# A change to a kernel

A Trainium2 kernel in raw Bass for eight cores. Each change is traced through the code before it is run; then its result is given, and at the end why.

## The inputs

From the reference program:

~~~python
kernel_name = 'mk_macaron_d1_jaxref_1024_bb3f45'
def setup_inputs(seed: int = 0):
    np.random.seed(seed)
    _w = jnp.asarray
    def _L0_attn_setup():
        import jax, jax.numpy as jnp
        import numpy as np
        B, S, E, H = (4, 4096, 1024, 16)
        D = E // H
        def _xavier(key, out_f, in_f):
            lim = float(np.sqrt(6.0 / (in_f + out_f)))
            return jax.random.uniform(key, (out_f, in_f), jnp.float32, -lim, lim)
        def _feature_map(t):
            return jax.nn.elu(t) + 1.0
        key = jax.random.key(seed)
        ks = jax.random.split(key, 9)
        x = jax.random.normal(ks[0], (B, S, E), jnp.float32)
        Wq = _xavier(ks[1], E, E)
        Wk = _xavier(ks[2], E, E)
        Wv = _xavier(ks[3], E, E)
        Wo = _xavier(ks[4], E, E)
        bq = jnp.zeros((E,), jnp.float32)
        bk = jnp.zeros((E,), jnp.float32)
        bv = jnp.zeros((E,), jnp.float32)
        bo = jnp.zeros((E,), jnp.float32)
        return {'x': x, 'Wq': Wq, 'bq': bq, 'Wk': Wk, 'bk': bk, 'Wv': Wv, 'bv': bv, 'Wo': Wo, 'bo': bo}
    _L0_attn_in = _L0_attn_setup()
    def _L0_ffn_setup():
        import jax, jax.numpy as jnp
        import numpy as np
        DIM = 1024
        MOE_HID = 512
        SHARED_HID = 2048
        N_EXPERTS = 16
        TOP_K = 2
        NORM_TOPK_PROB = True
        key = jax.random.key(seed)
        ks = jax.random.split(key, 9)
        s = 0.02
        x = jax.random.normal(ks[0], (2, 1024, DIM), dtype=jnp.float32)
        Wg = jax.random.normal(ks[1], (N_EXPERTS, DIM), dtype=jnp.float32) * s
        We_gate = jax.random.normal(ks[2], (N_EXPERTS, MOE_HID, DIM), dtype=jnp.float32) * s
        We_up = jax.random.normal(ks[3], (N_EXPERTS, MOE_HID, DIM), dtype=jnp.float32) * s
        We_down = jax.random.normal(ks[4], (N_EXPERTS, DIM, MOE_HID), dtype=jnp.float32) * s
        Ws_gate = jax.random.normal(ks[5], (SHARED_HID, DIM), dtype=jnp.float32) * s
        Ws_up = jax.random.normal(ks[6], (SHARED_HID, DIM), dtype=jnp.float32) * s
        Ws_down = jax.random.normal(ks[7], (DIM, SHARED_HID), dtype=jnp.float32) * s
        Wsg = jax.random.normal(ks[8], (1, DIM), dtype=jnp.float32) * s
        return {'x': x, 'Wg': Wg, 'We_gate': We_gate, 'We_up': We_up, 'We_down': We_down, 'Ws_gate': Ws_gate, 'Ws_up': Ws_up, 'Ws_down': Ws_down, 'Wsg': Wsg}
    _L0_ffn_in = _L0_ffn_setup()
    _d = {
        "L0_attn_x": _L0_attn_in["x"],
        "L0_attn_Wq": _L0_attn_in["Wq"],
        "L0_attn_bq": _L0_attn_in["bq"],
        "L0_attn_Wk": _L0_attn_in["Wk"],
        "L0_attn_bk": _L0_attn_in["bk"],
        "L0_attn_Wv": _L0_attn_in["Wv"],
        "L0_attn_bv": _L0_attn_in["bv"],
        "L0_attn_Wo": _L0_attn_in["Wo"],
        "L0_attn_bo": _L0_attn_in["bo"],
        "L0_ffn_Wg": _L0_ffn_in["Wg"],
        "L0_ffn_We_gate": _L0_ffn_in["We_gate"],
        "L0_ffn_We_up": _L0_ffn_in["We_up"],
        "L0_ffn_We_down": _L0_ffn_in["We_down"],
        "L0_ffn_Ws_gate": _L0_ffn_in["Ws_gate"],
        "L0_ffn_Ws_up": _L0_ffn_in["Ws_up"],
        "L0_ffn_Ws_down": _L0_ffn_in["Ws_down"],
        "L0_ffn_Wsg": _L0_ffn_in["Wsg"],
    }
    _x0 = _d["L0_attn_x"]
    _d["L0_attn_x"] = jax.random.normal(jax.random.fold_in(jax.random.key(seed), 1), (8, 2048, 1024), dtype=_x0.dtype)
    del _x0
    return _d
~~~

## The kernel

This version passes the check below. Parts that the changes do not touch are left out, as marked.

~~~python
import numpy as np
from contextlib import ExitStack
import concourse.bass as bass
import concourse.mybir as mybir
from concourse.bass_utils import run_bass_kernel_spmd
F32 = mybir.dt.float32
BF16 = mybir.dt.bfloat16
I32 = mybir.dt.int32
AF = mybir.ActivationFunctionType
ALU = mybir.AluOpType
AX = mybir.AxisListType
D = 1024
T = 2048
KC = D // 128
NCH = T // 128
HID = 512
NEXP = 16
# ... lines 18 to 20 left out
LANES = 3
STEPS = 16
NSLOT = LANES * STEPS
NROW = NSLOT * 128
# ... lines 25 to 37 stand in the diff
    Wq_d = nc.dram_tensor("Wq_d", [128, KC * D], F32, kind="ExternalInput")
    Wk_d = nc.dram_tensor("Wk_d", [128, KC * D], F32, kind="ExternalInput")
    Wv_d = nc.dram_tensor("Wv_d", [128, KC * D], F32, kind="ExternalInput")
    Wo_d = nc.dram_tensor("Wo_d", [128, KC * D], F32, kind="ExternalInput")
    bq_d = nc.dram_tensor("bq_d", [128, KC], F32, kind="ExternalInput")
    bk_d = nc.dram_tensor("bk_d", [1, D], F32, kind="ExternalInput")
    bv_d = nc.dram_tensor("bv_d", [1, D], F32, kind="ExternalInput")
    bo_d = nc.dram_tensor("bo_d", [1, D], F32, kind="ExternalInput")
    wg_d = nc.dram_tensor("wg_d", [128, KC * 17], F32, kind="ExternalInput")
    WgA = nc.dram_tensor("WgA", [NEXP * 128, 4096], F32, kind="ExternalInput")
    WuA = nc.dram_tensor("WuA", [NEXP * 128, 4096], F32, kind="ExternalInput")
    WdA = nc.dram_tensor("WdA", [NEXP * 128, 4096], F32, kind="ExternalInput")
# ... lines 50 to 56 stand in the diff
    R1 = 16512
    R2 = R1 + 65536
    W3 = R2 + 32768
    SS = W3 + 73728
    WK = SS + 16384
    def at(name, off, shape, dtype=F32):
        return nc.alloc_sbuf_tensor_at(name, shape, dtype, offset=off)
    hsh = at("hsh", R1, [128, 16, T], BF16)
    xnTa = at("xnTa", R1, [128, KC, T], BF16)
    xn_tok = at("xn_tok", R1 + 32768, [128, NCH, D], BF16)
# ... lines 67 to 69 left out
    wgt = [at(f"wgt{l}", W3 + 24576 * l, [128, 4096], BF16) for l in range(LANES)]
    wup = [at(f"wup{l}", W3 + 24576 * l + 8192, [128, 4096], BF16) for l in range(LANES)]
    wdn = [at(f"wdn{l}", W3 + 24576 * l + 16384, [128, 4096], BF16) for l in range(LANES)]
# ... lines 73 to 81 left out
    Qf = [at(f"Qf{i}", W3 + 8192 * i, [128, KC, 512], BF16) for i in range(2)]
    x1r = [at(f"x1r{i}", W3 + 32768 + 4096 * i, [128, D]) for i in range(3)]
    Mw = at("Mw", W3 + 49152, [128, KC, D], BF16)
    KVTbd = at("KVTbd", W3 + 65536, [128, KC, 128], BF16)
    esel = at("esel", W3 + 67584, [16, KC * 128], BF16)
# ... lines 87 to 99 stand in the diff
    oh1 = at("oh1", WK + 3136, [128, 256])
    oh2 = at("oh2", WK + 4160, [128, 256])
    rM = at("rM", WK + 5184, [128, 272], BF16)
    rk = at("rk", WK + 5728, [128, 272])
    rT = at("rT", WK + 6816, [128, 256])
    cmp = at("cmp", WK + 7840, [128, 768])
    m1 = at("m1", WK + 10912, [128, 16])
    m2 = at("m2", WK + 10976, [128, 16])
    mx = at("mx", WK + 11040, [128, 16])
    nb = at("nb", WK + 11104, [128, 16])
    be = at("be", WK + 11168, [128, 16])
    bs = at("bs", WK + 11232, [128, 16])
# ... lines 112 to 117 stand in the diff
    kt = [at(f"kt{i}", WK + 4096 + 2048 * i, [128, 512]) for i in range(2)]
    kr = [at(f"kr{i}", WK + 8192 + 1024 * i, [128, 512], BF16) for i in range(2)]
    ke = [at(f"ke{i}", WK + 10240 + 1024 * i, [128, 512], BF16) for i in range(2)]
    Ksb = [at(f"Ksb{i}", WK + 12288 + 2048 * i, [128, D], BF16) for i in range(2)]
    Vsb = [at(f"Vsb{i}", WK + 16384 + 2048 * i, [128, D], BF16) for i in range(2)]
# ... lines 123 to 125 left out
    CO = WK + 21504
    identb = at("identb", CO, [128, 128], BF16)
# ... lines 128 to 130 left out
    posi = at("posi", CO + 1056, [128, 32], I32)
# ... lines 132 to 134 left out
    iotaB = at("iotaB", CO + 1504, [128, 48])
    iotaP = at("iotaP", CO + 1696, [128, 1])
# ... lines 137 to 141 left out
    sc = at("sc", CO + 2144, [128, 32])
    s2c = at("s2c", CO + 2272, [128, 16])
    mv = at("mv", CO + 2336, [128, NCH, 2])
    ve = at("ve", CO + 2464, [128, NCH])
    rs = at("rs", CO + 2528, [128, NCH])
# ... lines 147 to 152 stand in the diff
        htb = pb[3][:, :].bitcast(BF16)
        def sem(name):
# ... lines 155 to 171 stand in the diff
        s_sg, s_su, s_ssl, s_hs, s_sd = sem("s_sg"), sem("s_su"), sem("s_ssl"), sem("s_hs"), sem("s_sd")
        s_ex, s_scr, s_xa, s_xb, s_x1 = sem("s_ex"), sem("s_scr"), sem("s_xa"), sem("s_xb"), sem("s_x1")
        s_k, s_kt, s_kr, s_kn, s_ke, s_kf = sem("s_k"), sem("s_kt"), sem("s_kr"), sem("s_kn"), sem("s_ke"), sem("s_kf")
        s_v, s_vv, s_kv, s_ka, s_khl = sem("s_v"), sem("s_vv"), sem("s_kv"), sem("s_ka"), sem("s_khl")
        s_ks, s_ksm, s_kvt, s_m, s_ma, s_md = sem("s_ks"), sem("s_ksm"), sem("s_kvt"), sem("s_m"), sem("s_ma"), sem("s_md")
        s_q, s_qr, s_qn, s_qe, s_qf = sem("s_q"), sem("s_qr"), sem("s_qn"), sem("s_qe"), sem("s_qf")
        s_den, s_da, s_rbf, s_r, s_qz = sem("s_den"), sem("s_da"), sem("s_rbf"), sem("s_r"), sem("s_qz")
        s_o, s_xo, s_x2 = sem("s_o"), sem("s_xo"), sem("s_x2")
        block = ctx.enter_context(nc.Block())
        def wait(e, s, v):
            if v > 0:
                e.wait_ge(s, v)
        def half(ap, n):
            return ap[:, n * 512:(n + 1) * 512]
        def ch(c):
            return slice(c * 128, (c + 1) * 128)
        def over_e(tile, ncol, n):
            return bass.AP(tile, 0, [[tile.shape[1], 128], [1, ncol], [0, n]])
        def over_c(tile, n, ncol):
            return bass.AP(tile, 0, [[tile.shape[1], 128], [0, n], [1, ncol]])
# ... lines 192 to 197 stand in the diff
                i = n * 16 + c
                src = xn1[c % 2] if n == 1 else xn_tok[:, c, :]
                e.wait_ge(s_nx, i + 1)
                wait(e, s_xe, i)
                if n == 0 and c == 0:
                    e.wait_ge(s_c, 9)
                if n == 1 and c == 0:
                    e.wait_ge(s_bxe, NSLOT)
# ... lines 206 to 208 left out
            def lg(f, c):
                e.wait_ge(s_xe, LNF[f] * 16 + c + 1)
                if c == 0 and f == 0:
                    e.wait_ge(d_wg, 16)
# ... lines 213 to 218 left out
            def rank(f):
                e.wait_ge(s_rt, f * NRT + 16)
                if f == 1:
                    e.wait_ge(s_x2, 32)
                e.matmul(pb[4][:, 0:272], trib[:, :], rM[:, :], start=True, stop=False)
                for c in range(NCH):
                    m = e.matmul(bass.AP(pb[4], (c + 1) * 16, [[512, 128], [16, 16 - c], [1, 16]]), onesb[:, :],
# ... lines 226 to 231 stand in the diff
                e.wait_ge(d_ss[j % 4], 16 * (f * 4 + j // 4 + 1))
                wait(e, s_ssl, u)
                if u == 64:
                    e.wait_ge(s_da, 4)
                    e.wait_ge(s_qz, 32)
                for kc in range(KC):
                    m = e.matmul(pb[6][:, :], ss[j % 4][:, ch(kc)], xnT[:, kc, t * 512:(t + 1) * 512],
                                 start=(kc == 0), stop=(kc == KC - 1))
                m.then_inc(s_sg, 1)
                wait(e, s_hs, u)
                for kc in range(KC):
                    m = e.matmul(pb[7][:, :], ss[j % 4][:, ch(8 + kc)], xnT[:, kc, t * 512:(t + 1) * 512],
                                 start=(kc == 0), stop=(kc == KC - 1))
# ... lines 245 to 288 stand in the diff
            def hid_t(f, p):
                g = f * NSLOT + p
                e.wait_ge(s_h, g + 1)
                wait(e, s_hte, g)
                if p == 0:
                    e.wait_ge(s_rt, f * NRT + 1)
                for hc in range(4):
# ... lines 296 to 302 stand in the diff
                    gate_up(f, p)
                    if p + 1 < NSLOT:
                        bxt(f, p + 1)
# ... lines 306 to 315 left out
            def sh_down(f, c):
# ... lines 317 to 320 left out
                elif c == 1:
                    e.wait_ge(s_y0, NSLOT * (f + 1))
# ... lines 323 to 519 left out
        def _(e):
            def evac(n, c):
# ... lines 522 to 528 left out
                e.activation(dst[:, :, ch(c)], xtb.rearrange("p (k q) -> p k q", q=128), AF.Copy).then_inc(s_xe, 1)
            def s_silu(f, s):
                u = f * 64 + s
                e.wait_ge(s_sg, u + 1)
                wait(e, s_hs, u)
                e.activation(ssg[:, :], pb[6][:, :], AF.Silu).then_inc(s_ssl, 1)
            def blocks(f):
                for s in range(S_ROUTE[f] + 2, S_PRE[f]):
                    s_silu(f, s)
                e.wait_ge(s_rt, NRT * (f + 1))
                for p in range(-1, NSLOT + 1):
                    g = f * NSLOT + p
                    if 0 <= p < NSLOT:
                        e.wait_ge(s_g, g + 1)
                        wait(e, s_h, g)
# ... lines 544 to 551 stand in the diff
                        wait(e, d_ys[(p - 1) % 2], 16 * (f * 24 + (p - 1) // 2))
                        e.activation(half(ysb[(p - 1) % 2], 0), pb[4][:, :], AF.Copy).then_inc(s_y0, 1)
                    if 0 <= p < NSLOT:
                        for s in range(s_first(f, p), s_first(f, p + 1)):
                            s_silu(f, s)
                wait(e, s_scr, 8 * f)
                e.activation(ex[:, 0:16], dl[:, :], AF.Exp).then_inc(s_ex, 1)
                e.activation(ex[:, 16:32], l16[:, :], AF.Exp, scale=-1.0).then_inc(s_ex, 1)
            def key_map(c):
                for n in range(2):
                    i = 2 * c + n
                    e.wait_ge(s_kt, i + 1)
                    wait(e, s_kf, i - 1)
# ... lines 565 to 569 left out
            def query_map(t, qc):
                q = t * 8 + qc
                if q == 0:
                    e.wait_ge(s_kf, 32)
                    e.wait_ge(s_ke, 32)
                    e.wait_ge(s_nbq, 1)
                e.wait_ge(s_q, q + 1)
                wait(e, s_qf, q - 1)
                e.activation(kr[q % 2][:, :], pb[q % 2][:, :], AF.Relu, bias=bq[:, qc:qc + 1]).then_inc(s_qr, 1)
                wait(e, s_qe, q - 1)
                e.activation(kt[q % 2][:, :], pb[q % 2][:, :], AF.Relu, bias=nbq[:, qc:qc + 1],
                             scale=-1.0).then_inc(s_qn, 1)
                e.wait_ge(s_qn, q + 1)
                e.activation(ke[q % 2][:, :], kt[q % 2][:, :], AF.Exp, scale=-1.0).then_inc(s_qe, 1)
# ... lines 584 to 594 stand in the diff
            for c in range(NCH):
                evac(1, c)
                key_map(c)
# ... lines 598 to 625 left out
        def _(e):
# ... lines 627 to 636 left out
            def norm(n, c, src):
                i = n * 16 + c
                e.wait_ge(s_rs, i + 1)
                if n == 1:
                    if c == 0:
                        e.wait_ge(d_ys[0], 16 * 24)
                        e.wait_ge(d_ys[1], 16 * 24)
# ... lines 644 to 650 left out
                e.tensor_scalar(dst, src[:, :], mv[:, c, 0:1], rs[:, c:c + 1],
                                op0=ALU.subtract, op1=ALU.mult).then_inc(s_nx, 1)
            def s_mul(f, s):
                u = f * 64 + s
                j, t = SUNIT[s]
# ... lines 656 to 662 stand in the diff
            def route(f):
                b = f * NRT
                e.wait_ge(s_lg, f * 16 + 16)
                if f == 1:
# ... lines 667 to 672 left out
                    e.wait_ge(s_ex, 2)
                    e.wait_ge(s_scr, 8)
                    e.wait_ge(d_yg[0], 16 * 11)
# ... lines 676 to 686 stand in the diff
                e.tensor_copy(l16[:, :], bass.AP(rL, 16, [[272, 128], [17, 16]])).then_inc(s_rt, 1)
                e.tensor_reduce(m1[:, :], L3, axis=AX.X, op=ALU.max).then_inc(s_rt, 1)
                e.wait_ge(s_rt, b + 3)
                e.tensor_tensor(v3(rA, 16, 16), L3, over_e(m1, 16, 16), op=ALU.is_equal).then_inc(s_rt, 1)
                e.wait_ge(s_rt, b + 4)
                e.tensor_tensor(v3(rB, 16, 16), v3(rA, 16, 16), over_c(iotaD, 16, 16),
                                op=ALU.mult).then_inc(s_rt, 1)
                e.wait_ge(s_rt, b + 5)
                e.tensor_reduce(mx[:, :], v3(rB, 16, 16), axis=AX.X, op=ALU.max).then_inc(s_rt, 1)
                e.wait_ge(s_rt, b + 6)
                e.tensor_tensor(v3(oh1, 16, 16), v3(rB, 16, 16), over_e(mx, 16, 16),
                                op=ALU.is_equal).then_inc(s_rt, 1)
                e.wait_ge(s_rt, b + 7)
                e.scalar_tensor_tensor(v3(rA, 16, 16), v3(oh1, 16, 16), -BIG, L3,
                                       op0=ALU.mult, op1=ALU.add).then_inc(s_rt, 1)
                s_mul(f, S_ROUTE[f])
                e.wait_ge(s_rt, b + 8)
                e.tensor_reduce(m2[:, :], v3(rA, 16, 16), axis=AX.X, op=ALU.max).then_inc(s_rt, 1)
# ... lines 705 to 723 left out
                e.tensor_tensor(v3(cmp, 16, 16), bass.AP(rk, 256, [[272, 128], [1, 16], [0, 16]]),
                                over_c(iotaJ, 16, 16), op=ALU.is_gt).then_inc(s_rt, 1)
                e.wait_ge(s_rt, b + 18)
                e.tensor_reduce(nb[:, :], v3(cmp, 16, 16), axis=AX.X, op=ALU.add).then_inc(s_rt, 1)
# ... lines 728 to 731 left out
                e.tensor_tensor(bs[:, :], be[:, :], nb[:, :], op=ALU.subtract).then_inc(s_rt, 1)
                e.wait_ge(s_rt, b + 21)
                e.scalar_tensor_tensor(v3(rT, 16, 16), over_c(bs, 16, 16), 128.0,
                                       bass.AP(rk, 0, [[272, 128], [16, 16], [1, 16]]),
                                       op0=ALU.mult, op1=ALU.add).then_inc(s_rt, 1)
                e.wait_ge(s_rt, b + 22)
                e.tensor_tensor(rA[:, :], oh1[:, :], rT[:, :], op=ALU.mult).then_inc(s_rt, 1)
                e.tensor_tensor(rB[:, :], oh2[:, :], rT[:, :], op=ALU.mult).then_inc(s_rt, 1)
                e.wait_ge(s_rt, b + 23)
                e.tensor_reduce(posf[:, 0:16], v3(rA, 16, 16), axis=AX.X, op=ALU.add).then_inc(s_rt, 1)
                e.wait_ge(s_rt, b + 24)
# ... lines 743 to 767 stand in the diff
                    g = f * NSLOT + p
                    if p < NSLOT:
                        e.wait_ge(s_sl, g + 1)
                        e.wait_ge(s_u, g + 1)
                        wait(e, s_ht, g)
                        e.tensor_mul(ht[:, :], sg[:, :], pb[1][:, :]).then_inc(s_h, 1)
                    if p >= 1:
                        e.wait_ge(s_d, 2 * (g - 1) + 2)
                        wait(e, d_ys[(p - 1) % 2], 16 * (f * 24 + (p - 1) // 2))
# ... lines 777 to 784 stand in the diff
                b = 8 * f
                e.wait_ge(s_ex, 2 * f + 2)
                if f:
                    e.wait_ge(s_x1, 32)
                e.tensor_scalar(ex1[:, :], ex[:, :], 1.0, None, op0=ALU.add).then_inc(s_scr, 1)
# ... lines 790 to 792 left out
                e.tensor_scalar(sc[:, :], ex1[:, :], 0.5, None, op0=ALU.mult).then_inc(s_scr, 1)
                e.wait_ge(s_scr, b + 3)
                e.tensor_tensor(s2c[:, :], sc[:, 0:16], ex[:, 0:16], op=ALU.mult).then_inc(s_scr, 5)
                e.wait_ge(s_scr, b + 8)
            def combine_routed(f, c):
                y = f * 32 + 2 * c
                e.wait_ge(d_xr[f][c % 3], 16 * (c // 3 + 1))
                e.wait_ge(d_yg[y % 3], 16 * (y // 3 + 1))
                e.scalar_tensor_tensor(xin[c % 3][:, :], yg[y % 3][:, :], sc[:, c:c + 1], xin[c % 3][:, :],
                                       op0=ALU.mult, op1=ALU.add).then_inc(s_xa, 1)
# ... lines 803 to 959 left out
        def _(e):
# ... lines 961 to 969 left out
            def load_ss(f, j):
                if f == 0 and j >= 4:
                    s = 12 + j - 4 if j < 8 else 4 * (j - 4) + 3
                    e.wait_ge(s_su, s + 1)
                if f == 1 and j < 4:
                    e.wait_ge(s_k, 32)
                if f == 1 and j >= 4:
                    s = 12 + j - 4 if j < 8 else 4 * (j - 4) + 3
                    e.wait_ge(s_su, 64 + s + 1)
                e.dma_start(ss[j % 4][:, :], Ss_d[j, :, :]).then_inc(d_ss[j % 4], 16)
            def fetch(dst, table, b, s):
                e.indirect_dma_start(out=dst[:, :], out_offset=None, in_=table[:, :],
                                     in_offset=bass.IndirectOffsetOnAxis(ap=idx[:, b:b + 1], axis=0),
                                     bounds_check=last_row, oob_is_err=False).then_inc(s, 16)
            def load_gate(f, p):
                l = p % LANES
                if p >= LANES:
                    e.wait_ge(s_g, f * NSLOT + p - LANES + 1)
                fetch(wgt[l], WgA, blk(p), d_gt[l])
            def load_up(f, p):
                l = p % LANES
                if p >= LANES:
                    e.wait_ge(s_u, f * NSLOT + p - LANES + 1)
                fetch(wup[l], WuA, blk(p), d_up[l])
            def load_down(f, p):
                l = p % LANES
# ... lines 996 to 1059 stand in the diff
                        e.dma_start(wsd[:, :], Wsd_d[:, :]).then_inc(d_wsd, 16)
                        if f == 0:
                            e.dma_start(wk.rearrange("p k o -> p (k o)"), Wk_d[:, :]).then_inc(d_wk, 16)
            def gather(f, q):
                y = f * 32 + q
                c, k = q // 2, q % 2
                if q == 0:
                    e.wait_ge(s_d, 2 * NSLOT * (f + 1))
                    e.wait_ge(d_ys[0], 16 * 24 * (f + 1))
                    e.wait_ge(d_ys[1], 16 * 24 * (f + 1))
# ... lines 1070 to 1074 left out
                e.indirect_dma_start(out=yg[y % 3][:, :], out_offset=None, in_=y_d[:, :],
                                     in_offset=bass.IndirectOffsetOnAxis(ap=posi[:, i:i + 1], axis=0)
                                     ).then_inc(d_yg[y % 3], 16)
            e.memset(identb[:, :], 0.0).then_inc(s_c, 1)
            e.memset(onesb[:, :], 1.0).then_inc(s_c, 1)
            e.memset(mhalf[:, :], -0.5).then_inc(s_c, 1)
            e.dma_start(wg.rearrange("p k g -> p (k g)"), wg_d[:, :]).then_inc(d_wg, 16)
            e.wait_ge(s_c, 2)
            e.affine_select(out=identb[:, :], in_=identb[:, :], compare_op=ALU.not_equal, fill=1.0, base=0,
# ... lines 1084 to 1103 stand in the diff
            for q in range(3):
                gather(0, q)
            e.dma_start(wq.rearrange("p k o -> p (k o)"), Wq_d[:, :]).then_inc(d_wq, 16)
            def kacc(c):
# ... lines 1108 to 1110 left out
                else:
                    e.wait_ge(s_ka, c)
                    e.tensor_tensor(Kacc[:, :], Kacc[:, :], Ksb[c % 2][:, :], op=ALU.add).then_inc(s_ka, 1)
# ... lines 1114 to 1130 left out
            e.affine_select(out=bass.AP(esel, 0, [[KC * 128, 16], [128, KC], [64, 2], [1, 64]]),
                            in_=bass.AP(esel, 0, [[KC * 128, 16], [128, KC], [64, 2], [1, 64]]),
                            compare_op=ALU.not_equal, fill=1.0, base=0,
                            pattern=[[-2, KC], [-1, 2], [0, 64]], channel_multiplier=1).then_inc(s_es, 1)
# ... lines 1135 to 1139 left out
            e.tensor_tensor(kslo[:, :], Kacc[:, :], kshi[:, :], op=ALU.subtract).then_inc(s_khl, 1)
            e.wait_ge(s_kv, 16)
            e.memset(ksmat[:, :, :], 0.0).then_inc(s_z0, 1)
            for j in range(4):
                load_ss(1, j)
            def resid_bias(c):
                e.wait_ge(d_x1r[c % 3], 16 * (c // 3 + 1))
                e.tensor_tensor(x1r[c % 3][:, :], x1r[c % 3][:, :], bob[:, :], op=ALU.add).then_inc(s_xo, 1)
            for c in range(3):
                resid_bias(c)
            for c in range(NCH):
# ... lines 1151 to 1186 stand in the diff
                e.dma_start(xin[c][:, :], x_in[c * 128:(c + 1) * 128, :]).then_inc(d_xr[0][c], 16)
            e.dma_start(bkb[:, :], bass.AP(bk_d, 0, [[0, 128], [1, D]])).then_inc(d_bo, 16)
            e.dma_start(bvb[:, :], bass.AP(bv_d, 0, [[0, 128], [1, D]])).then_inc(d_bo, 16)
            e.dma_start(bob[:, :], bass.AP(bo_d, 0, [[0, 128], [1, D]])).then_inc(d_bo, 16)
            for c in range(NCH):
                e.wait_ge(s_x1, 2 * c + 2)
                e.dma_start(x1_d[c * 128:(c + 1) * 128, :], xin[c % 3][:, :]).then_inc(d_xst[c % 3], 16)
                if c + 3 < NCH:
                    e.wait_ge(d_xst[c % 3], 16 * (c // 3 + 1))
                    e.wait_ge(s_nx, 16 + c + 1)
# ... lines 1197 to 1201 left out
            e.wait_ge(s_khl, 2)
            for c in range(3):
                e.dma_start(x1r[c][:, :], x1_d[c * 128:(c + 1) * 128, :]).then_inc(d_x1r[c], 16)
# ... lines 1205 to 1213 stand in the diff
            for i in range(3):
                e.wait_ge(d_x2s[i], 16 * ((18 - i) // 3))
            for c in range(3):
# ... lines 1217 to 1226 left out
def _stage(inputs):
# ... lines 1228 to 1240 left out
    shared = {
# ... lines 1242 to 1270 left out
~~~

## The check

Each version is built for the chip and then run in the instruction-level simulator with its race detector on. The run must end, and the outputs must be finite and agree with the reference within bounds. A version can fail by a data race, a semaphore race, a deadlock, NaN or inf, wrong values, a read of memory that it has not written, or a refusal by the build. The simulator fills memory that was never written with NaN and refuses most reads of bytes that still belong to an earlier tile.

## Change 1, to the kernel above

~~~diff
--- before.py
+++ after.py
@@ -25,13 +25,14 @@
 SKIP = 65536.0
 SUNIT = [(s % 4, s // 4) if s < 16 else (s // 4, s % 4) for s in range(64)]
 S_ROUTE = (12, 3)
-S_PRE = (26, 20)
-S_SLOT = ([3, 2] + [1] * 33 + [0] * 13, [3, 2] + [1] * 39 + [0] * 7)
-NRT = 35
+S_PRE = (20, 13)
+S_SLOT = ([2] * 6 + [1] * 32 + [0] * 10, [2] * 13 + [1] * 25 + [0] * 10)
+NRT = 46
 def s_first(f, p):
     return S_PRE[f] + sum(S_SLOT[f][:p])
 def blk(p):
-    return (p % LANES) * STEPS + p // LANES
+    step = p // LANES
+    return (step, NSLOT - 1 - step, STEPS + step)[p % LANES]
 def build():
     nc = bass.Bass("TRN2", target_bir_lowering=False)
     x_in = nc.dram_tensor("x_in", [T, D], F32, kind="ExternalInput")
@@ -50,7 +51,7 @@
     Ss_d = nc.dram_tensor("Ss_d", [16, 128, 2048], F32, kind="ExternalInput")
     Wsd_d = nc.dram_tensor("Wsd_d", [128, 16 * D], F32, kind="ExternalInput")
     out = nc.dram_tensor("out", [T, D], F32, kind="ExternalOutput")
-    xs_d = nc.dram_tensor("xs_d", [NROW, D], BF16)
+    xn_d = nc.dram_tensor("xn_d", [T, D], BF16)
     y_d = nc.dram_tensor("y_d", [NROW, D], F32)
     x1_d = nc.dram_tensor("x1_d", [T, D], F32)
     x2_d = nc.dram_tensor("x2_d", [T, D], F32)
@@ -87,13 +88,13 @@
     ss = [at(f"ss{i}", SS + 4096 * i, [128, 2048], BF16) for i in range(4)]
     wk = at("wk", SS, [128, KC, D], BF16)
     ysb = [at(f"ysb{i}", WK + 4096 * i, [128, D]) for i in range(2)]
-    hT = [at(f"hT{i}", WK + 8192 + 1024 * i, [128, 512], BF16) for i in range(2)]
-    ht = at("ht", WK + 10240, [128, 512], BF16)
-    sg = at("sg", WK + 11264, [128, 512], BF16)
-    xgT = [at(f"xgT{i}", WK + 12288 + 2048 * i, [128, KC, 128], BF16) for i in range(2)]
-    xg = [at(f"xg{i}", WK + 16384 + 2048 * i, [128, D], BF16) for i in range(2)]
-    ssg = at("ssg", WK + 20480, [128, 512], BF16)
-    zt = at("zt", WK + 16384, [128, D], BF16)
+    hT = at("hT", WK + 8192, [128, 512], BF16)
+    ht = at("ht", WK + 9216, [128, 512], BF16)
+    sg = at("sg", WK + 10240, [128, 512], BF16)
+    xgT = at("xgT", WK + 11264, [128, KC, 128], BF16)
+    xg = [at(f"xg{i}", WK + 13312 + 2048 * i, [128, D], BF16) for i in range(3)]
+    ssg = at("ssg", WK + 19456, [128, 512], BF16)
+    iotaC = at("iotaC", WK + 20992, [128, 32])
     rL = at("rL", WK, [128, 17 * 16])
     rA = at("rA", WK + 1088, [128, 256])
     rB = at("rB", WK + 2112, [128, 256])
@@ -112,6 +113,13 @@
     eb = at("eb", WK + 11296, [128, 48])
     same = at("same", WK + 11488, [128, 48])
     posf = at("posf", WK + 11680, [128, 32])
+    rowf = at("rowf", WK + 11808, [128, 32])
+    blkf = at("blkf", WK + 11936, [128, 32])
+    blki = at("blki", WK + 12064, [128, 32], I32)
+    rowA = at("rowA", W3 + 49152, [128, 32, 128], BF16)
+    blkB = at("blkB", W3 + 57344, [128, 32, 96], BF16)
+    blkE = at("blkE", W3 + 63488, [128, 32, 48], BF16)
+    iotaR = at("iotaR", W3 + 66560, [128, 128])
     xn1 = [at(f"xn1_{i}", WK + 2048 * i, [128, D], BF16) for i in range(2)]
     kshi = at("kshi", WK, [128, D], BF16)
     kslo = at("kslo", WK + 2048, [128, D], BF16)
@@ -147,6 +155,7 @@
     st = [at(f"st{i}", CO + 2592 + 64 * i, [128, 2, 6]) for i in range(2)]
     bq = at("bq", CO + 2720, [128, KC])
     nbq = at("nbq", CO + 2752, [128, KC])
+    tok = at("tok", CO - 256, [128, 48], I32)
     with ExitStack() as ctx:
         pb = [ctx.enter_context(nc.psum_tensor(f"pb{i}", [128, 512], F32)) for i in range(8)]
         xtb = pb[2][:, :].bitcast(BF16)
@@ -155,17 +164,19 @@
             return ctx.enter_context(nc.semaphore(name))
         def sems(name, n):
             return [sem(f"{name}{i}") for i in range(n)]
-        d_wg, d_sc, d_z, d_bq, d_bo = sem("d_wg"), sem("d_sc"), sem("d_z"), sem("d_bq"), sem("d_bo")
+        d_wg, d_bq, d_bo = sem("d_wg"), sem("d_bq"), sem("d_bo")
+        d_xn = sem("d_xn")
         d_ss, d_gt, d_up, d_dn = sems("d_ss", 4), sems("d_gt", 3), sems("d_up", 3), sems("d_dn", 3)
         d_wsd, d_wk, d_wv, d_wq, d_wo = sem("d_wsd"), sem("d_wk"), sem("d_wv"), sem("d_wq"), sem("d_wo")
         d_yg, d_xin = sems("d_yg", 3), sems("d_xin", 6)
         d_xr = [sems("d_xra", 3), sems("d_xrb", 3)]
         d_xst, d_x1r, d_x2s, d_out = sems("d_xst", 3), sems("d_x1r", 3), sems("d_x2s", 3), sems("d_out", 3)
-        d_xg, d_ys = sems("d_xg", 2), sems("d_ys", 2)
-        s_c, s_nbq, s_zt, s_es, s_z0 = sem("s_c"), sem("s_nbq"), sem("s_zt"), sem("s_es"), sem("s_z0")
+        d_xg, d_ys = sems("d_xg", 3), sems("d_ys", 2)
+        s_c, s_nbq, s_es, s_z0 = sem("s_c"), sem("s_nbq"), sem("s_es"), sem("s_z0")
         s_bn, s_mv, s_ve, s_rs = sem("s_bn"), sem("s_mv"), sem("s_ve"), sem("s_rs")
         s_nx, s_xt, s_xe = sem("s_nx"), sem("s_xt"), sem("s_xe")
         s_lg, s_rt, s_rk = sem("s_lg"), sem("s_rt"), sem("s_rk")
+        s_ir, s_bh, s_tk = sem("s_ir"), sem("s_bh"), sem("s_tk")
         s_bx, s_bxe, s_g, s_u, s_sl = sem("s_bx"), sem("s_bxe"), sem("s_g"), sem("s_u"), sem("s_sl")
         s_h, s_ht, s_hte, s_d = sem("s_h"), sem("s_ht"), sem("s_hte"), sem("s_d")
         s_y0, s_y1 = sem("s_y0"), sem("s_y1")
@@ -192,6 +203,10 @@
         def v3(tile, a, b):
             return bass.AP(tile, 0, [[tile.shape[1], 128], [b, a], [1, b]])
         LNF = (0, 2)
+        def landed(f, l, step):
+            if l == 0:
+                return 16 * (f * (STEPS + 1) + step + 2)
+            return 16 * (f * STEPS + step + 1)
         @block.tensor
         def _(e):
             def xt(n, c):
@@ -226,6 +241,12 @@
                                  bass.AP(rM, c * 16, [[272, 128], [0, 16 - c], [1, 16]]),
                                  start=False, stop=(c == NCH - 1))
                 m.then_inc(s_rk, 1)
+            def row_list(f):
+                e.wait_ge(s_rt, f * NRT + 33)
+                e.wait_ge(s_bh, f + 1)
+                for i in range(32):
+                    m = e.matmul(pb[5][:, 0:96], rowA[:, i, :], blkB[:, i, :], start=(i == 0), stop=(i == 31))
+                m.then_inc(s_tk, 1)
             def shared(f, s):
                 u = f * 64 + s
                 j, t = SUNIT[s]
@@ -245,44 +266,44 @@
                 m.then_inc(s_su, 1)
             def bxt(f, p):
                 g = f * NSLOT + p
-                e.wait_ge(d_xg[p % 2], 16 * (f * 24 + p // 2 + 1))
+                e.wait_ge(d_xg[p % 3], 16 * (f * 16 + p // 3 + 1))
                 wait(e, s_bxe, g)
                 if p == 0:
                     e.wait_ge(s_xe, LNF[f] * 16 + 16)
                 for kc in range(KC):
-                    m = e.transpose(xtb[:, ch(kc)], xg[p % 2][:, ch(kc)], identb[:, :])
+                    m = e.transpose(xtb[:, ch(kc)], xg[p % 3][:, ch(kc)], identb[:, :])
                 m.then_inc(s_bx, 1)
             def gate_up(f, p):
                 g = f * NSLOT + p
                 l, step = p % LANES, p // LANES
                 e.wait_ge(s_bxe, g + 1)
-                e.wait_ge(d_gt[l], 16 * (f * STEPS + step + 1))
+                e.wait_ge(d_gt[l], landed(f, l, step))
                 wait(e, s_sl, g)
                 if f and p == 0:
                     e.wait_ge(s_qn, 32)
                 for kc in range(KC):
-                    m = e.matmul(pb[0][:, :], xgT[p % 2][:, kc, :], half(wgt[l], kc),
+                    m = e.matmul(pb[0][:, :], xgT[:, kc, :], half(wgt[l], kc),
                                  start=(kc == 0), stop=(kc == KC - 1))
                 m.then_inc(s_g, 1)
-                e.wait_ge(d_up[l], 16 * (f * STEPS + step + 1))
+                e.wait_ge(d_up[l], landed(f, l, step))
                 wait(e, s_h, g)
                 for kc in range(KC):
-                    m = e.matmul(pb[1][:, :], xgT[p % 2][:, kc, :], half(wup[l], kc),
+                    m = e.matmul(pb[1][:, :], xgT[:, kc, :], half(wup[l], kc),
                                  start=(kc == 0), stop=(kc == KC - 1))
                 m.then_inc(s_u, 1)
             def down(f, p):
                 g = f * NSLOT + p
                 l, step = p % LANES, p // LANES
                 e.wait_ge(s_hte, g + 1)
-                e.wait_ge(d_dn[l], 16 * (f * STEPS + step + 1))
+                e.wait_ge(d_dn[l], landed(f, l, step))
                 if p == 0:
-                    e.wait_ge(s_rt, f * NRT + 17)
+                    e.wait_ge(s_rt, f * NRT + 46)
                 wait(e, s_y0, g)
                 for n in range(2):
                     if n == 1:
                         wait(e, s_y1, g)
                     for hc in range(4):
-                        m = e.matmul(pb[4 + n][:, :], hT[p % 2][:, ch(hc)],
+                        m = e.matmul(pb[4 + n][:, :], hT[:, ch(hc)],
                                      wdn[l][:, hc * 1024 + n * 512:hc * 1024 + n * 512 + 512],
                                      start=(hc == 0), stop=(hc == 3))
                     m.then_inc(s_d, 1)
@@ -296,7 +317,10 @@
                     m = e.transpose(htb[:, ch(hc)], ht[:, ch(hc)], identb[:, :])
                 m.then_inc(s_ht, 1)
             def blocks(f):
-                for s in range(S_ROUTE[f] + 2, S_PRE[f]):
+                for s in range(S_ROUTE[f] + 2, S_ROUTE[f] + 4):
+                    shared(f, s)
+                row_list(f)
+                for s in range(S_ROUTE[f] + 4, S_PRE[f]):
                     shared(f, s)
                 bxt(f, 0)
                 for p in range(NSLOT):
@@ -544,8 +568,8 @@
                         e.activation(sg[:, :], pb[0][:, :], AF.Silu).then_inc(s_sl, 1)
                     if p + 1 < NSLOT:
                         e.wait_ge(s_bx, g + 2)
-                        wait(e, s_u, g)
-                        e.activation(xgT[(p + 1) % 2][:, :, :], xtb.rearrange("p (k q) -> p k q", q=128),
+                        wait(e, s_u, g + 1)
+                        e.activation(xgT[:, :, :], xtb.rearrange("p (k q) -> p k q", q=128),
                                      AF.Copy).then_inc(s_bxe, 1)
                     if p >= 1:
                         e.wait_ge(s_d, 2 * (g - 1) + 1)
@@ -584,11 +608,6 @@
             for t in range(4):
                 for i in range(4):
                     evac(0, 4 * t + i)
-                    if t == 1 and i < 3:
-                        if i == 0:
-                            e.wait_ge(s_zt, 1)
-                        e.dma_start(bass.AP(xs_d, i * 16 * 128 * D, [[D, 128], [128 * D, 16], [1, D]]),
-                                    bass.AP(zt, 0, [[D, 128], [0, 16], [1, D]])).then_inc(d_z, 16)
                 for i in range(4 if t < 3 else 2):
                     s_silu(0, 4 * t + i)
             blocks(0)
@@ -656,7 +675,7 @@
                 if u == 64:
                     e.wait_ge(s_q, 32)
                 if s == 32:
-                    e.wait_ge(d_sc, 512 * (f + 1))
+                    e.wait_ge(d_xn, 256 * (f + 1))
                 e.wait_ge(s_su, u + 1)
                 e.wait_ge(s_ssl, u + 1)
                 e.tensor_mul(hsh[:, j, t * 512:(t + 1) * 512], ssg[:, :], pb[7][:, :]).then_inc(s_hs, 1)
@@ -676,11 +695,12 @@
                     e.wait_ge(d_yg[1], 16 * 11)
                     e.wait_ge(d_yg[2], 16 * 10)
                     for l in range(LANES):
-                        e.wait_ge(d_gt[l], 16 * STEPS)
-                        e.wait_ge(d_up[l], 16 * STEPS)
-                        e.wait_ge(d_dn[l], 16 * STEPS)
+                        e.wait_ge(d_gt[l], landed(0, l, STEPS - 1))
+                        e.wait_ge(d_up[l], landed(0, l, STEPS - 1))
+                        e.wait_ge(d_dn[l], landed(0, l, STEPS - 1))
+                        e.wait_ge(d_xg[l], 16 * STEPS)
                 else:
-                    e.wait_ge(s_c, 9)
+                    e.wait_ge(s_c, 10)
                 L3 = bass.AP(rL, 0, [[272, 128], [17, 16], [1, 16]])
                 e.tensor_copy(rL[:, :], pb[3][:, 0:272]).then_inc(s_rt, 1)
                 e.wait_ge(s_rt, b + 1)
@@ -743,25 +763,53 @@
                 e.tensor_reduce(posf[:, 16:32], v3(rB, 16, 16), axis=AX.X, op=ALU.add).then_inc(s_rt, 1)
                 e.wait_ge(s_rt, b + 26)
                 e.tensor_copy(posi[:, :], posf[:, :]).then_inc(s_rt, 1)
-                e.tensor_tensor(v3(cmp, 48, 16), over_e(iotaB, 48, 16), over_c(be, 48, 16),
+                e.wait_ge(s_rt, b + 27)
+                e.tensor_scalar(blki[:, :], posi[:, :], -128, None, op0=ALU.bitwise_and).then_inc(s_rt, 1)
+                e.wait_ge(s_rt, b + 28)
+                e.tensor_copy(blkf[:, :], blki[:, :]).then_inc(s_rt, 1)
+                e.wait_ge(s_rt, b + 29)
+                e.tensor_tensor(rowf[:, :], posf[:, :], blkf[:, :], op=ALU.subtract).then_inc(s_rt, 1)
+                e.wait_ge(s_rt, b + 30)
+                wait(e, s_tk, f)
+                wait(e, s_bh, f)
+                e.tensor_tensor(blkE[:, :, :], over_c(iotaB, 32, 48), over_e(blkf, 32, 48),
+                                op=ALU.is_equal).then_inc(s_rt, 1)
+                e.wait_ge(s_rt, b + 31)
+                e.tensor_scalar(blkB[:, :, 0:48], blkE[:, :, :], iotaP[:, 0:1], None,
+                                op0=ALU.mult).then_inc(s_rt, 1)
+                e.wait_ge(s_ir, f + 1)
+                e.tensor_tensor(rowA[:, :, :], over_c(iotaR, 32, 128), over_e(rowf, 32, 128),
+                                op=ALU.is_equal).then_inc(s_rt, 1)
+                s_mul(f, S_ROUTE[f] + 2)
+                e.tensor_scalar(bs[:, :], be[:, :], 128.0, None, op0=ALU.mult).then_inc(s_rt, 1)
+                e.wait_ge(s_rt, b + 34)
+                e.tensor_tensor(v3(cmp, 48, 16), over_e(iotaB, 48, 16), over_c(bs, 48, 16),
                                 op=ALU.is_ge).then_inc(s_rt, 1)
-                e.wait_ge(s_rt, b + 28)
+                e.wait_ge(s_rt, b + 35)
                 e.tensor_reduce(eb[:, :], v3(cmp, 48, 16), axis=AX.X, op=ALU.add).then_inc(s_rt, 1)
-                e.wait_ge(s_rt, b + 29)
+                e.wait_ge(s_rt, b + 36)
                 e.tensor_scalar_min(eb[:, :], eb[:, :], 15.0).then_inc(s_rt, 1)
-                e.wait_ge(s_rt, b + 30)
-                e.tensor_tensor(same[:, 1:48], eb[:, 1:48], eb[:, 0:47], op=ALU.is_equal).then_inc(s_rt, 1)
-                e.wait_ge(s_rt, b + 31)
-                e.memset(bass.AP(same, 0, [[48, 128], [STEPS, LANES]]), 0.0).then_inc(s_rt, 1)
+                e.wait_ge(s_rt, b + 37)
+                e.tensor_tensor(same[:, 1:32], eb[:, 1:32], eb[:, 0:31], op=ALU.is_equal).then_inc(s_rt, 1)
+                e.tensor_scalar(same[:, 0:1], eb[:, 0:1], 0.0, None, op0=ALU.is_equal).then_inc(s_rt, 1)
+                e.tensor_tensor(same[:, 32:47], eb[:, 32:47], eb[:, 33:48], op=ALU.is_equal).then_inc(s_rt, 1)
+                e.wait_ge(s_rt, b + 38)
+                e.memset(bass.AP(same, 16, [[48, 128], [31, 2]]), 0.0).then_inc(s_rt, 1)
+                e.wait_ge(s_rt, b + 41)
                 e.tensor_scalar(eb[:, :], eb[:, :], 128.0, iotaP[:, 0:1], op0=ALU.mult,
                                 op1=ALU.add).then_inc(s_rt, 1)
-                e.wait_ge(s_rt, b + 33)
+                e.wait_ge(s_rt, b + 42)
                 e.scalar_tensor_tensor(eb[:, :], same[:, :], SKIP, eb[:, :], op0=ALU.mult,
                                        op1=ALU.add).then_inc(s_rt, 1)
-                e.wait_ge(s_rt, b + 34)
+                e.wait_ge(s_rt, b + 43)
                 e.tensor_copy(idx[:, :], eb[:, :]).then_inc(s_rt, 1)
+                s_mul(f, S_ROUTE[f] + 3)
+                e.wait_ge(s_tk, f + 1)
+                e.tensor_scalar(same[:, :], pb[5][:, 48:96], 128.0, None, op0=ALU.mult).then_inc(s_rt, 1)
+                e.wait_ge(s_rt, b + 45)
+                e.tensor_tensor(tok[:, :], same[:, :], pb[5][:, 0:48], op=ALU.add).then_inc(s_rt, 1)
             def blocks(f):
-                for s in range(S_ROUTE[f] + 2, S_PRE[f]):
+                for s in range(S_ROUTE[f] + 4, S_PRE[f]):
                     s_mul(f, s)
                 e.wait_ge(s_rt, NRT * (f + 1))
                 for p in range(NSLOT + 1):
@@ -777,8 +825,8 @@
                         e.tensor_copy(half(ysb[(p - 1) % 2], 1), pb[5][:, :]).then_inc(s_y1, 1)
                     if p < NSLOT:
                         e.wait_ge(s_ht, g + 1)
-                        wait(e, s_d, 2 * (g - 1))
-                        e.tensor_copy(hT[p % 2][:, :], htb[:, 0:512]).then_inc(s_hte, 1)
+                        wait(e, s_d, 2 * g)
+                        e.tensor_copy(hT[:, :], htb[:, 0:512]).then_inc(s_hte, 1)
                         for s in range(s_first(f, p), s_first(f, p + 1)):
                             s_mul(f, s)
             def scores(f):
@@ -996,64 +1044,70 @@
                 if p >= LANES:
                     e.wait_ge(s_d, 2 * (f * NSLOT + p - LANES + 1))
                 fetch(wdn[l], WdA, blk(p), d_dn[l])
-            def scatter(k, c):
-                i = k * 16 + c
-                e.indirect_dma_start(out=xs_d[:, :], out_offset=bass.IndirectOffsetOnAxis(ap=posi[:, i:i + 1], axis=0),
-                                     in_=xn_tok[:, c, :], in_offset=None).then_inc(d_sc, 16)
-            def ss_after(f, p):
-                lo = 0 if p < 0 else s_first(f, p)
-                hi = s_first(f, p + 1)
+            def rows_in(f, p):
+                if p >= LANES:
+                    e.wait_ge(s_bx, f * NSLOT + p - LANES + 1)
+                b = blk(p)
+                e.indirect_dma_start(out=xg[p % 3][:, :], out_offset=None, in_=xn_d[:, :],
+                                     in_offset=bass.IndirectOffsetOnAxis(ap=tok[:, b:b + 1], axis=0)
+                                     ).then_inc(d_xg[p % 3], 16)
+            def first_experts(part):
+                if part == 0:
+                    e.dma_start(wgt[0][:, :], WgA[0:128, :]).then_inc(d_gt[0], 16)
+                    e.dma_start(wup[0][:, :], WuA[0:128, :]).then_inc(d_up[0], 16)
+                if part == 1:
+                    e.dma_start(wdn[0][:, :], WdA[0:128, :]).then_inc(d_dn[0], 16)
+                    e.dma_start(wgt[1][:, :], WgA[1920:2048, :]).then_inc(d_gt[1], 16)
+                if part == 2:
+                    e.dma_start(wup[1][:, :], WuA[1920:2048, :]).then_inc(d_up[1], 16)
+                    e.dma_start(wdn[1][:, :], WdA[1920:2048, :]).then_inc(d_dn[1], 16)
+            def ss_after(f, lo, hi):
                 for s in range(lo, hi):
                     j, t = SUNIT[s]
                     if t == 3 and j + 4 < 16:
                         load_ss(f, j + 4)
             def dispatch(f):
-                e.wait_ge(s_nx, LNF[f] * 16 + 16)
-                e.wait_ge(s_rt, f * NRT + 27)
-                if f == 0:
-                    e.wait_ge(d_z, 48)
-                else:
-                    e.wait_ge(s_bx, NSLOT)
-                for c in range(8):
-                    scatter(0, c)
-                e.wait_ge(s_rt, f * NRT + 35)
-                if f == 1:
-                    e.wait_ge(s_o, 32)
-                    e.wait_ge(s_q, 32)
-                load_gate(f, 0)
-                for c in range(8, 16):
-                    scatter(0, c)
-                load_up(f, 0)
-                for c in range(8):
-                    scatter(1, c)
-                load_down(f, 0)
-                for c in range(8, 16):
-                    scatter(1, c)
-                load_gate(f, 1)
-                if f == 1:
-                    for i in range(3):
-                        e.wait_ge(d_x2s[i], 16 * ((18 - i) // 3))
-                    e.wait_ge(s_nx, 48)
-                load_up(f, 1)
-                load_down(f, 1)
                 if f == 1:
                     e.wait_ge(s_m, 16)
                     e.wait_ge(s_r, 32)
+                    e.wait_ge(s_o, 32)
+                else:
+                    e.wait_ge(s_nx, 16)
+                e.iota(iotaR[:, :], pattern=[[1, 128]], base=0, channel_multiplier=0,
+                       allow_small_or_imprecise_dtypes=True).then_inc(s_ir, 1)
+                e.wait_ge(s_rt, f * NRT + 31)
+                e.tensor_tensor(blkB[:, :, 48:96], blkE[:, :, :], over_e(iotaC, 32, 48),
+                                op=ALU.mult).then_inc(s_bh, 1)
+                if f == 0:
+                    ss_after(f, 0, 14)
+                e.wait_ge(s_rt, f * NRT + 46)
+                e.wait_ge(d_xn, 256 * (f + 1))
+                for p in range(LANES):
+                    rows_in(f, p)
+                e.wait_ge(d_gt[0], 16 * (f * (STEPS + 1) + 1))
+                load_gate(f, 0)
+                e.wait_ge(d_up[0], 16 * (f * (STEPS + 1) + 1))
+                load_up(f, 0)
+                e.wait_ge(d_dn[0], 16 * (f * (STEPS + 1) + 1))
+                load_down(f, 0)
+                e.wait_ge(s_bh, f + 1)
                 load_gate(f, 2)
                 load_up(f, 2)
-                ss_after(f, -1)
+                ss_after(f, 14 if f == 0 else 0, min(16, S_PRE[f]))
                 load_down(f, 2)
+                ss_after(f, 16, S_PRE[f])
             def blocks(f):
                 dispatch(f)
                 sent = False
                 for p in range(NSLOT):
                     if p + LANES < NSLOT:
+                        rows_in(f, p + LANES)
                         load_gate(f, p + LANES)
                         load_up(f, p + LANES)
                     if p >= 1 and p + LANES - 1 < NSLOT:
                         load_down(f, p + LANES - 1)
                     if p >= 1:
-                        ss_after(f, p - 1)
+                        ss_after(f, s_first(f, p - 1), s_first(f, p))
                     if s_first(f, p) == 64 and not sent:
                         sent = True
                         e.wait_ge(s_su, 64 * (f + 1))
@@ -1084,20 +1138,24 @@
                             pattern=[[-1, 128]], channel_multiplier=1).then_inc(s_c, 1)
             e.affine_select(out=trib[:, :], in_=onesb[:, :], compare_op=ALU.is_gt, fill=0.0, base=0,
                             pattern=[[1, 128]], channel_multiplier=-1).then_inc(s_c, 1)
-            for j in range(4):
-                load_ss(0, j)
+            load_ss(0, 0)
             e.iota(iotaD[:, :], pattern=[[-1, 16]], base=16, channel_multiplier=0,
                    allow_small_or_imprecise_dtypes=True).then_inc(s_c, 1)
             e.iota(iotaJ[:, :], pattern=[[128, 16]], base=0, channel_multiplier=0,
                    allow_small_or_imprecise_dtypes=True).then_inc(s_c, 1)
-            e.iota(iotaB[:, :], pattern=[[1, 48]], base=0, channel_multiplier=0,
+            e.iota(iotaB[:, :], pattern=[[128, 48]], base=0, channel_multiplier=0,
                    allow_small_or_imprecise_dtypes=True).then_inc(s_c, 1)
             e.iota(iotaP[:, :], pattern=[[0, 1]], base=0, channel_multiplier=1,
                    allow_small_or_imprecise_dtypes=True).then_inc(s_c, 1)
-            e.memset(zt[:, :], 0.0).then_inc(s_zt, 1)
-            e.wait_ge(s_c, 9)
+            e.iota(iotaC[:, :], pattern=[[0, 2], [1, 16]], base=0, channel_multiplier=0,
+                   allow_small_or_imprecise_dtypes=True).then_inc(s_c, 1)
+            e.wait_ge(s_c, 10)
             for c in range(NCH):
                 rstd(0, c)
+                if c in (1, 3, 5):
+                    load_ss(0, (c + 1) // 2)
+                if c in (7, 9, 11):
+                    first_experts((c - 7) // 2)
             blocks(0)
             e.wait_ge(s_u, NSLOT)
             e.dma_start(wv.rearrange("p k o -> p (k o)"), Wv_d[:, :]).then_inc(d_wv, 16)
@@ -1151,36 +1209,43 @@
                 rstd(2, c)
                 if c + 3 < NCH:
                     resid_bias(c + 3)
+                if c == 8:
+                    e.wait_ge(s_q, 32)
+                    first_experts(1)
+            e.wait_ge(s_o, 32)
+            first_experts(0)
+            for i in range(3):
+                e.wait_ge(d_x2s[i], 16 * ((18 - i) // 3))
+            e.wait_ge(s_nx, 48)
+            first_experts(2)
             blocks(1)
             for q in range(32):
                 gather(1, q)
         @block.sync
         def _(e):
             def blocks(f):
-                e.wait_ge(d_sc, 512 * (f + 1))
-                e.wait_ge(s_rt, NRT * (f + 1))
-                for p in range(2):
-                    e.dma_start(xg[p][:, :], xs_d[blk(p) * 128:(blk(p) + 1) * 128, :]).then_inc(d_xg[p], 16)
-                for p in range(NSLOT + 2):
+                for p in range(NSLOT):
                     g = f * NSLOT + p
-                    if p + 2 < NSLOT:
-                        b = blk(p + 2)
-                        e.wait_ge(s_bx, g + 1)
-                        e.dma_start(xg[p % 2][:, :], xs_d[b * 128:(b + 1) * 128, :]).then_inc(d_xg[p % 2], 16)
-                    if p >= 2:
-                        b = blk(p - 2)
-                        e.wait_ge(s_y0, g - 1)
-                        e.wait_ge(s_y1, g - 1)
-                        if f and p < 4:
-                            e.wait_ge(d_yg[p % 2], 16 * 11)
-                            e.wait_ge(d_yg[2], 16 * 10)
-                        e.dma_start(y_d[b * 128:(b + 1) * 128, :], ysb[p % 2][:, :]).then_inc(d_ys[p % 2], 16)
+                    b = blk(p)
+                    e.wait_ge(s_y0, g + 1)
+                    e.wait_ge(s_y1, g + 1)
+                    if f and p < 2:
+                        e.wait_ge(d_yg[p], 16 * 11)
+                        e.wait_ge(d_yg[2], 16 * 10)
+                    e.dma_start(y_d[b * 128:(b + 1) * 128, :], ysb[p % 2][:, :]).then_inc(d_ys[p % 2], 16)
+            def rows_out(c):
+                e.dma_start(xn_d[c * 128:(c + 1) * 128, :], xn_tok[:, c, :]).then_inc(d_xn, 16)
             e.dma_start(xin6[0][:, :], x_in[0:128, :]).then_inc(d_xin[0], 16)
             e.dma_start(bq[:, :], bq_d[:, :]).then_inc(d_bq, 16)
             for c in range(1, NCH):
                 if c >= 6:
                     e.wait_ge(s_nx, c - 5)
                 e.dma_start(xin6[c % 6][:, :], x_in[c * 128:(c + 1) * 128, :]).then_inc(d_xin[c % 6], 16)
+                if c >= 6:
+                    rows_out(c - 6)
+            for c in range(NCH - 6, NCH):
+                e.wait_ge(s_nx, c + 1)
+                rows_out(c)
             blocks(0)
             e.wait_ge(s_d, 2 * NSLOT)
             for c in range(3):
@@ -1205,9 +1270,13 @@
             for c in range(NCH):
                 e.wait_ge(s_x2, 2 * c + 2)
                 e.dma_start(x2_d[c * 128:(c + 1) * 128, :], x1r[c % 3][:, :]).then_inc(d_x2s[c % 3], 16)
+                e.wait_ge(s_nx, 32 + c + 1)
+                if c == 0:
+                    for l in range(LANES):
+                        e.wait_ge(d_xg[l], 16 * STEPS)
+                rows_out(c)
                 if c + 3 < NCH:
                     e.wait_ge(d_x2s[c % 3], 16 * (c // 3 + 1))
-                    e.wait_ge(s_nx, 32 + c + 1)
                     e.dma_start(x1r[c % 3][:, :], x1_d[(c + 3) * 128:(c + 4) * 128, :]).then_inc(d_x1r[c % 3], 16)
             blocks(1)
             e.wait_ge(s_d, 4 * NSLOT)
~~~

### Trace

1. Hunks in order.
- Constants: `S_PRE`, `S_SLOT`, `NRT` 46, new `blk`.
- DRAM: `xs_d` becomes `xn_d`.
- WK tiles: single `hT` and `xgT`, three `xg`, moved `ssg`, new `iotaC`.
- `rowA`/`blkB`/`blkE`/`iotaR` in lane 2 of W3; `tok` at CO-256.
- Semaphores `d_xn`, `s_ir`, `s_bh`, `s_tk`, third `d_xg`; `landed`.
- Tensor: `row_list` on `pb[5]`, single-buffer reads. Scalar: `xgT` copy wait, zero-fill removed.
- Vector: `route` tail, `hT` wait.
- GPSIMD: scatters become gathers, `first_experts`, spread `load_ss`.
- Sync: `rows_out`, store loop.

2. Unit totals. f=0: 20 + 12 + 32 = 64. f=1: 13 + 26 + 25 = 64. `blk` gives 0..15, 47..32 and 16..31, so each of 48 blocks appears once.

3. `s_rt` count after `posi` at b+27: blki 28, blkf 29, rowf 30, blkE 31, blkB low 32, rowA 33, bs 34, cmp 35, reduce 36, min 37, three `same` writes 38-40, memset 41, eb 42 and 43, idx 44, scaled `same` 45, `tok` 46. The waits name these values and the total equals NRT. Does the memset of columns 16 and 47 run too early at `b + 38`? Column 16 belongs to write 38, and no other write covers 47; columns 0..47 are all written before `b + 43` reads them.

4. Is the token list right? `iotaB` is now 128b, and `blkf` is the position with its low seven bits cleared, so `blkE` is one-hot by block and `rowA` one-hot by row. The matmul sums p into columns 0..47 and c into 48..95; values 0..127 and 0..15 are exact in bf16. Each occupied position has one token; an empty one gives 0, a legal row. `tok` = 128c + p ≤ 2047. Each vector instruction has one PSUM tensor input. `bitwise_and` takes int32 and -128: the Trainium skill's page on DVE scalar operands says an immediate is a raw 32-bit pattern in bit-vector mode. How the builder encodes the Python integer is unseen.

5. Skipped weights. Lane 0 starts with expert 0 through `first_experts`, then `load_gate(f, 0)` is skipped when `same[0]`, meaning `eb[0] == 0`. Lane 1 starts at block 47. At most 32 + 15 = 47 blocks are occupied, so `eb[47]` is clipped to 15, and rows 1920..2047 are expert 15. Later lane 1 blocks compare with b+1. Lane 2 forces block 16. Lane 0 increments 17 times per pass: `landed(0,0,0)` = 32, `landed(1,0,0)` = 304 = 272 + 32. Lane 1 gets one preload and 15 fetches, 256 per pass.

6. Lane 2 scratch. `rowA` is W3+49152..57344, `blkB` to 63488, `blkE` to 66560, `iotaR` to 67072. Can `load_gate(f, 2)` overwrite `rowA` under the matmul? It follows `s_rt` 46, which follows vector's `e.wait_ge(s_tk, f + 1)`; closed. In f=1 `Mw` and `KVTbd` lie there: GPSIMD waits `s_m`, `s_r`, `s_o`, and vector's writes follow logits of every chunk, which follow the output products. Halves of `blkB` are disjoint; `row_list` waits both `s_rt` 33 and `s_bh`.

7. Preloads in f=0 start after `rstd(0, 7)` into W3+0..49152. Does `xin6` lie there? Its line is left out. The iota into lane 2 waits `s_nx` 16, which fits a 24576-byte `xin6` at W3+49152. In f=1, part 1 (16384..32768) waits `s_q`, part 0 (`Qf`) waits `s_o`, part 2 (`x1r`) waits `d_x2s` and `s_nx` 48.

8. Can the early `e.wait_ge(s_q, 32)` at c == 8 hang? By then `rstd(2, 8)` has been issued, so chunks through 8 can finish. If the last query group needed normalisation of chunk 9, it would be a cycle; the two `Qf` buffers suggest queries run one group ahead. The ordering lines are left out.

9. Likewise `load_ss(0, 3)` follows `rstd(0, 5)`. A vector order placing `s_mul(0, 3)` before statistics of chunk 5 would hang; those lines are left out, and nothing printed shows it.

10. `row_list` ordering in f=0. Vector reaches 33 after `s_mul` 12; `s_mul(0, 14)` and `s_mul(0, 15)` need tensor units 14 and 15, which precede `row_list`. Scalar's silus 14..19 precede its `s_rt` wait. GPSIMD's `ss_after(f, 0, 14)` needs `s_su` 14 only, before row 46. Tensor units 16..19 use j=4, loaded there. No cycle.

11. Single buffers. `xgT` copy p+1 waits `s_u` g+1, after both readers of slot p; up(p) waits `d_up` and `s_h` of p-1. `hT` copy waits `s_d` 2g, already required just above by the `ysb` copy, `2 * (g - 1) + 2`. Neither adds a cycle. `pb[5]`: down at p=0 waits `s_rt` 46, after the `tok` read.

12. Gathers. `rows_in` slot p%3 waits `s_bx` p-2, and transposes wait 16(16f + p//3 + 1). All 16 `rows_out` are covered by `d_xn` 256(f+1), a full total. In f=1 the first `rows_out` waits all `d_xg` at 256, so `xn_d` is not overwritten under a gather. `hsh` over `xn_tok` waits `d_xn` at s = 32. `tok` rewriting waits `d_xg` in `route`.

13. WK space. `xg` ends at 19456, `ssg` at 20480, `iotaC` is 20992..21120 and `tok` 21248..21440, below CO. `xgT` covers `rowf` and neighbours, but scalar waits the full `s_rt` first. `iotaC` must survive attention; lines 123 to 125 could hold another tile there, unseen. `s_c` counts ten, and GPSIMD waits 10.

14. Sync stores wait `s_y0`/`s_y1` g+1 and reuse `ysb` by parity; the evacuations wait `d_ys`, as counts require. Removed zero-fill is unneeded since `xs_d` is gone.

15. Weighing: no printed line yields a fault. The riskiest new access is the lane 2 scratch under weight loads, closed by `e.wait_ge(s_tk, f + 1)`. Residual doubt lies in the hidden orders of steps 8 and 9 and the hidden addresses. The forecast is a pass.

Verdict before the run: it passes the check (chance of passing: 68 in 100).

### Result

The version passed the check. It also gave the right result on a Trainium2 chip.

## Why change 1 passed

A near version failed with a data race:

~~~text
RaceCondition: Single-core race (core 0)
WRITE(ss1_85) without proper synchronization with prior op WRITE(ss1_85) that updates d_ss1 to 96, but this WRITE only waited on d_ss1 >= 80. Both are SDMA packets (numbered per (queue, engine) ring, over the whole run, in the order their producers registered them): prior is packets on SWDGE queue 0 (qPoolDynamic) engines 0,1,2,3,4,5,6,7,8,9,10,11,12,13,14,15 (#268 on engine 0); current is packets on SWDGE queue 0 (qPoolDynamic) engines 0,1,2,3,4,5,6,7,8,9,10,11,12,13,14,15 (#279 on engine 0): same ring (engine 0), but no packet from #268 up to (not including) #279 carries DMB or WB, and a bit [cut]
[cut]
~~~

From that version to this one:

~~~diff
--- before.py
+++ after.py
@@ -1094,5 +1094,5 @@
                 load_gate(f, 2)
                 load_up(f, 2)
-                ss_after(f, 14 if f == 0 else 0, 16)
+                ss_after(f, 14 if f == 0 else 0, min(16, S_PRE[f]))
                 load_down(f, 2)
                 ss_after(f, 16, S_PRE[f])
~~~

The riskiest place is the split of the `ss` reloads between `dispatch` and the block loop. With `S_PRE = (20, 13)`, `ss_after(f, 14 if f == 0 else 0, min(16, S_PRE[f]))` covers units 0 to 12 at f=1, and the loop resumes at `s_first(1, 0)` = 13, so each reload is issued once. At f=0 the ranges are 0–14, 14–16 and 16–20, and the loop starts at 20.

The near version ended that call at 16. At f=1 it covered units 13, 14 and 15, and the loop issued them again. `SUNIT[13]` is (1, 3), so `load_ss(1, 5)` ran twice into `ss[1]`. `d_ss[1]` stands at 64 after the four f=0 loads, 80 after j=1 and 96 after the first j=5.

Both j=5 loads wait only for `s_su` 78, that is unit 13, whose matmul had waited for `d_ss[1]` at 80. Nothing made the second load wait for 96. This matches the message: prior write to 96, current write waited on 80.

The message applies the rule that the Trainium skill's DMA page states: sharing a ring or queue does not order two DMAs, and the ordering a kernel author has is a wait for the first one's full completion count. The message adds that no packet between the two writes on the shared ring carried a barrier.

The trace in hindsight. The forecast was right. Step 5's lane counts (17 and 16 increments) and step 6's scratch wait hold on recount. The trace left a gap: step 2 added the units to 64 and step 10 followed `ss_after` only for f=0, so the f=1 handover at unit 13 was never tested. Steps 7, 8, 9 and 13 rested on left-out lines (`xin6`, query order, statistics order, other tiles over `iotaC`). The pass shows that no hang, race or wrong value came of them in the simulator, and the chip's result was right as well.

To carry over. When a reload range is split between a prologue and a loop with per-pass constants, compute both ends of each part for every pass: an overlap issues the same DMA twice into one buffer with no wait on the first one's completion.
